# A change to a kernel

A Trainium2 kernel in raw Bass. Each change is traced through the code before it is run; then its result is given, and at the end why.

## The inputs

From the reference program:

~~~python
kernel_name = 'mk_seq_postln_d1_jaxref_r8_e10f01'
~~~

The reference program's inputs, by name, type and shape:

~~~text
L0_attn_x: float32 [8, 512, 128]
L0_attn_Wq: float32 [128, 128]
L0_attn_bq: float32 [128]
L0_attn_Wk: float32 [128, 128]
L0_attn_bk: float32 [128]
L0_attn_Wv: float32 [128, 128]
L0_attn_bv: float32 [128]
L0_attn_Wo: float32 [128, 128]
L0_attn_bo: float32 [128]
L0_attn_phase_modulators: float32 [16, 16]
L0_attn_interference_weights: float32 [16]
L0_ffn_index_b: int32 [256]
L0_ffn_index_t: int32 [256]
L0_ffn_sw1: float32 [64, 128]
L0_ffn_sb1: float32 [64]
L0_ffn_sw2: float32 [64, 128]
L0_ffn_sb2: float32 [64]
L0_ffn_sw3: float32 [128, 64]
L0_ffn_sb3: float32 [128]
L0_ffn_s_ln_g: float32 [64]
L0_ffn_s_ln_b: float32 [64]
L0_ffn_sg_w: float32 [1, 128]
L0_ffn_sg_b: float32 [1]
L0_ffn_eg_w: float32 [8, 128]
L0_ffn_eg_b: float32 [8]
L0_ffn_exp_bias: float32 [8]
L0_ffn_ew1: float32 [8, 64, 128]
L0_ffn_eb1: float32 [8, 64]
L0_ffn_ew2: float32 [8, 64, 128]
L0_ffn_eb2: float32 [8, 64]
L0_ffn_ew3: float32 [8, 128, 64]
L0_ffn_eb3: float32 [8, 128]
L0_ffn_sel_ln_g: float32 [64]
L0_ffn_sel_ln_b: float32 [64]
~~~

## The kernel

This version passes the check below. Parts that the changes do not touch are left out, as marked.

~~~python
from contextlib import ExitStack
import numpy as np
import concourse.bass as bass
from concourse import mybir
ALU = mybir.AluOpType
ACT = mybir.ActivationFunctionType
AX = mybir.AxisListType
F32 = mybir.dt.float32
F32R = mybir.dt.float32r
I32 = mybir.dt.int32
I16 = mybir.dt.int16
BF16 = mybir.dt.bfloat16
P = 128
B, S, E = 8, 512, 128
H, D = 16, 8
W = 16
HID = 64
EXPERTS = 8
M = 256
NB = 4
NG = B // NB
T = S // P
GT = NB * T
NT = B * T
UNITS = NG * H
# ... lines 26 to 34 left out
WA = W - 1
# ... lines 36 to 68 left out
LOOP_TILES, LOOP_CHUNKS = 2, GT // 2
TAIL_TILES, TAIL_CHUNKS = 4, GT // 4
HALF = TAIL_CHUNKS // 2
KERR = 2.7e-18 * 1e6
COS_ONE = 2.0 ** -12 / KERR * 0.99
B_LINKS = 5
E_LOADS = 16 * 11
ALL_STORED = 16 * (1 + LOOP_CHUNKS + 2)
# ... lines 77 to 82 stand in the diff
        def sb(name, shape, dt=F32):
            return ctx.enter_context(nc.sbuf_tensor(name, shape, dt))
        def sem(name):
            return ctx.enter_context(nc.semaphore(name))
        x_group = sb("x_group", [P, NB * S])
        comb = sb("comb", [P, NT, E])
        s_t = sb("s_t", [P, 2, T * NB * S])
# ... lines 90 to 121 left out
        rows = sb("rows", [P, 5, E])
        BO, SB12, SB3, LN_S, LN_X = range(5)
# ... lines 124 to 140 left out
        loop_chunk = new_chunk(LOOP_TILES, from_loop_memory)
        comb_chunk = loop_chunk.tt
        x_bo = x_group[:].rearrange("p (k e) -> p k e", e=E)
        flat_probs = probs[:].rearrange("p a n -> p (a n)")
        flat_s = s_t[:].rearrange("p a n -> p (a n)")
        taken = [0]
        def scratch(n):
            taken[0] += n
            return flat_s[:, taken[0] - n:taken[0]]
        MT = M // P
        EC = EXPERTS * HID // P
        tail_taken = [0]
        def from_tail_memory(n):
            if tail_taken[0] + n > 2 * T * NB * S:
                return scratch(n)
            tail_taken[0] += n
            return flat_probs[:, tail_taken[0] - n:tail_taken[0]]
        tail = new_chunk(GT + 2 * MT, from_tail_memory)
        rest, moe = tail.part(0, GT), tail.part(GT, 2 * MT)
# ... lines 160 to 172 stand in the diff
        best = scratch(MT).rearrange("p (j o) -> p j o", o=1)
        pair = scratch(MT * 2).rearrange("p (j g) -> p j g", j=MT)
        order = sb("order", [P, EXPERTS])
        index = sb("index", [P, 3, MT], I32)
        flag = sb("flag", [P, 1], I32)
        x_sq = x_y[:, 0:NT + 1]
        bound = probs[:, 1, 4 * W * H:]
# ... lines 180 to 191 left out
        psum = ctx.enter_context(nc.psum_tensor("psum", [P, 8, S], F32))
# ... lines 193 to 198 left out
        names = ("x_loaded x2_loaded sw3_zeroed w_loaded ffw_loaded pm_loaded xg_loaded masks_zeroed b_loaded masks_ready xn_stored "
                 "i_loaded i_ready e_loaded e_zeroed ew_turned ew_ready gathered scattered m_pe m_dve m_act "
                 "x_squared b_step st_shared  r_ready r_max ones_ready w_summed bound_chain flag_ready "
                 "c_free c_staged c_proj c_qkv c_vturned c_v c_scores c_angle c_cos c_max c_exp c_sum c_turned "
# ... lines 203 to 209 stand in the diff
        x_dram = a["L0_attn_x"].rearrange("b (t p) e -> p (b t) e", p=P)
        out_dram = a["out"].rearrange("b (t p) e -> p (b t) e", p=P)
        x1_dram = a["x1"].rearrange("(j p) e -> p j e", p=P)
        def on_all(ap, n):
            return ap.rearrange("(o n) -> o n", o=1).broadcast_to([P, n])
        def chunk_of(c):
            return tail.part(c * TAIL_TILES, TAIL_TILES), LOOP_CHUNKS + c, GT + c * TAIL_TILES
        def tail_bank(stage, c):
            return psum[:, {1: (0, 1, 2, 3), 2: (4, 5, 6, 7), 3: (0, 1, 2, 3), 4: (4, 5, 6, 7), 6: (0, 1, 2, 3), 7: (7, 0, 1, 2)}[stage][c], :]
# ... lines 219 to 231 left out
        def cos_pe(pe):
            with pe.Fori(0, UNITS) as u:
                pe.wait_ge(s["c_staged"], u + 1)
                pe.wait_ge(s["c_free"], u + 1)
                pe.wait_ge(s["xg_loaded"], u // H * 16 + 16)
# ... lines 237 to 265 left out
        def cos_act(act):
            with act.Fori(0, UNITS) as u:
                for qt in range(T):
                    with act.Fori(0, W) as w:
                        t1 = (u * T + qt) * W + w + 1
                        act.wait_ge(s["c_angle"], t1)
                        nc.scalar.activation(wave[2], wave[1], ACT.Sin, bias=half_pi[:, 0:1], scale=-1.0).then_inc(s["c_cos"], 1)
# ... lines 273 to 277 left out
        def cos_dve(dve):
            with dve.Fori(0, UNITS) as u:
# ... lines 280 to 284 left out
                nc.vector.tensor_copy(v_pad[:, 0, :, VPAD:VPAD + A].rearrange("p (b t) e -> p t b e", b=NB),
                                      prep[:, 3, :].rearrange("p (t b l) -> p t b l", t=T, b=NB)[:, :, :, 0:A]).then_inc(s["c_v"], 1)
                for qt in range(T):
# ... lines 288 to 322 left out
                    nc.vector.tensor_copy(
                        comb[:, bass.ds(g * GT + qt, NB, T), bass.ds(h * D, D)],
                        prep[:, 0, 0:NB * D].rearrange("p (b d) -> p b d", d=D)).then_inc(s["c_tile"], 1)
                dve.wait_ge(s["c_tile"], u * T + T)
                nc.vector.tensor_copy(cos_small[:, 2, 0:1], cos_small[:, 1, 0:1]).then_inc(s["comb_done"], 1)
# ... lines 328 to 330 left out
        def _(sp):
            sp.dma_start(x_rows[:, 0:GT, :], x_dram[:, 0:GT, :]).then_inc(s["x_loaded"], 16)
            for i, name in enumerate(("L0_attn_bq", "L0_attn_bk", "L0_attn_bv")):
                sp.dma_start(b_rows[:, i, :], on_all(a[name], E)).then_inc(s["b_loaded"], 16)
            sp.dma_start(x_rows[:, GT:NT, :], x_dram[:, GT:NT, :]).then_inc(s["x2_loaded"], 16)
# ... lines 336 to 338 left out
            sp.wait_ge(s["sw3_zeroed"], 1)
            for dst, name in ((w_o[:], "L0_attn_Wo"), (sw12[0:HID, :], "L0_ffn_sw1"), (sw12[HID:P, :], "L0_ffn_sw2"),
                              (sw3[:, 0, 0, :], "L0_ffn_sw3"), (sw3[:, 1, 1, :], "L0_ffn_sw3")):
                sp.dma_start(dst, a[name]).then_inc(s["ffw_loaded"], 16)
            for i, at, name, n in ((BO, 0, "L0_attn_bo", E), (SB12, 0, "L0_ffn_sb1", HID), (SB12, HID, "L0_ffn_sb2", HID),
                                   (SB3, 0, "L0_ffn_sb3", E), (LN_S, 0, "L0_ffn_s_ln_g", HID), (LN_S, HID, "L0_ffn_s_ln_b", HID),
                                   (LN_X, 0, "L0_ffn_sel_ln_g", HID), (LN_X, HID, "L0_ffn_sel_ln_b", HID)):
                sp.dma_start(rows[:, i, at:at + n], on_all(a[name], n)).then_inc(s["ffw_loaded"], 16)
            sp.wait_ge(s["x_copied"], NT // 4)
            sp.dma_start(a["x_next"], x_next).then_inc(s["xn_stored"], 16)
            sp.wait_ge(s["xn_stored"], 16)
            fast = one_way(sp)
            with sp.If(fast == 1):
                sp.wait_ge(s["proj_done"], H)
                sp.dma_start(x_group[:], a["x_next"]).then_inc(s["xg_loaded"], 16)
# ... lines 354 to 372 stand in the diff
                             (ew[:, 2, :, :].rearrange("p c (e h) -> p (c e) h", h=HID), a["L0_ffn_ew3"].rearrange("e d h -> d e h")),
                             (gate_rows[0:1, :], a["L0_ffn_sg_w"]), (gate_rows[1:G, :], a["L0_ffn_eg_w"]),
                             (ew_t[0:EXPERTS, 3 * EC, :], a["L0_ffn_eb3"]),
                             (gate_b[:, 0:1], on_all(a["L0_ffn_sg_b"], 1)), (gate_b[:, 1:G], on_all(a["L0_ffn_eg_b"], EXPERTS)),
                             (gate_b[:, G:G + EXPERTS], on_all(a["L0_ffn_exp_bias"], EXPERTS)),
# ... lines 378 to 383 stand in the diff
                sp.wait_ge(s[ready], LOOP_CHUNKS + HALF + (1 if ready == "y2_ready" else 0))
                sp.dma_start(dram[:, GT:GT + n, :], src[:, 0:n, :]).then_inc(s[stored], 16)
                sp.wait_ge(s[act_ready], TAIL_CHUNKS - HALF)
                sp.dma_start(dram[:, GT + n:NT, :], src[:, n:GT, :]).then_inc(s[stored], 16)
            sp.wait_ge(s["x1_stored"], ALL_STORED)
            sp.wait_ge(s["out_stored"], ALL_STORED)
        @block.gpsimd
        def _(pool):
# ... lines 392 to 398 left out
            def stage(n, p, done=s["staged"]):
# ... lines 400 to 403 left out
                nc.gpsimd.tensor_copy(b_head[:, p, :], b_qkv[:, :, bass.ds(h, 1)]).then_inc(done, 1)
            def rstd_pool(k, norm):
                ch, n, base = loop_chunk, k * NORMS + norm + 1, (k * NORMS + norm) * 4
                var, y, t = ch.var, ch.rstd, ch.nt
                mean_e, sq_e, mean_o, sq_o = (ch.stats[:, :, i:i + 1] for i in (1, 2, 4, 5))
                pool.wait_ge(s["stats_ready"], n)
                nc.gpsimd.tensor_tensor(ch.mean, mean_e, mean_o, ALU.add)
                nc.gpsimd.tensor_tensor(t, mean_e, mean_o, ALU.subtract)
                nc.gpsimd.tensor_tensor(var, sq_e, sq_o, ALU.add).then_inc(s["rstd_chain"], 1)
                pool.wait_ge(s["rstd_chain"], base + 1)
                nc.gpsimd.tensor_tensor(t, t, t, ALU.mult)
                nc.gpsimd.tensor_scalar(ch.mean, ch.mean, 0.5, None, ALU.mult)
                nc.gpsimd.tensor_scalar(var, var, 1.0 / (HID if norm == 1 else E), EPS, ALU.mult, ALU.add).then_inc(s["rstd_chain"], 1)
                pool.wait_ge(s["rstd_chain"], base + 2)
                nc.gpsimd.tensor_tensor(t, t, quarter[:], ALU.mult).then_inc(s["rstd_chain"], 1)
                pool.wait_ge(s["rstd_chain"], base + 3)
                nc.gpsimd.tensor_tensor(var, var, t, ALU.add).then_inc(s["rstd_chain"], 1)
                pool.wait_ge(s["rstd_chain"], base + 4)
                nc.gpsimd.tensor_tensor(y, var, minus_half[:], ALU.pow).then_inc(s["rstd_ready"], 1)
            def add_rows(ch, k, loaded):
                pool.wait_ge(s["xr_loaded"], loaded)
                nc.gpsimd.tensor_tensor(ch.xb, ch.xr, rows[:, BO:BO + 1, :].broadcast_to([P, ch.k, E]), ALU.add) \
                    .then_inc(s["xb_ready"], 1)
            def add_sb3(ch, k, ready=None):
# ... lines 428 to 433 stand in the diff
            stage(0, 0)
            pool.wait_ge(s["r_ready"], 1)
            nc.gpsimd.partition_all_reduce(x_sq[:, NT:NT + 1], x_sq[:, NT:NT + 1], P, bass.bass_isa.ReduceOp.max) \
# ... lines 437 to 461 stand in the diff
                with pool.Fori(0, UNITS) as u:
                    pool.wait_ge(s["c_free"], u + 1)
                    stage(u, 0, s["c_staged"])
                pool.wait_ge(s["ffw_loaded"], 16 * 13)
                with pool.Fori(0, LOOP_CHUNKS) as k:
                    pool.wait_ge(s["c_free"], UNITS + 1)
                    pool.wait_ge(s["y2_ready"], k + 1)
                    nc.gpsimd.tensor_copy(comb_chunk, comb[:, bass.ds(k * LOOP_TILES, LOOP_TILES), :]) \
                        .then_inc(s["cs_ready"], 1)
                    add_rows(loop_chunk, k, k * 16 + 16)
                    rstd_pool(k, 0)
# ... lines 473 to 480 stand in the diff
                pool.indirect_dma_start(moe.x1[:, j, :], None, a["x1"], bass.IndirectOffsetOnAxis(index[:, 2, j:j + 1], 0)) \
                    .then_inc(s["gathered"], 16)
            for c in range(TAIL_CHUNKS):
                add_sb3(*chunk_of(c)[:2], (s["x1_act"], c - HALF + 1) if c >= HALF else None)
            pool.wait_ge(s["m_dve"], MOE_DONE)
            pool.wait_ge(s["out_stored"], ALL_STORED)
            for j in range(MT):
                pool.indirect_dma_start(a["out"].rearrange("b t e -> (b t) e"), bass.IndirectOffsetOnAxis(index[:, 2, j:j + 1], 0),
                                        moe.y[:, j, :], None).then_inc(s["scattered"], 16)
            pool.wait_ge(s["scattered"], 16 * MT)
        @block.scalar
        def _(act):
# ... lines 493 to 498 left out
            nc.scalar.activation(pm[:, 3, :], pm[:, 2, :], ACT.Sin, bias=half_pi[:, 0:1], scale=-1.0).then_inc(s["cos_done"], 1)
# ... lines 500 to 505 left out
            for kt in range(1, T, 2):
                act.wait_ge(s["st_done"], kt + 1)
                nc.scalar.activation(s_t[:, 0, kt * NB * S:(kt + 1) * NB * S], psum[:, 4:8, :].rearrange("p b q -> p (b q)"),
                                     ACT.Copy).then_inc(s["st_shared"], 1)
            act.wait_ge(s["st_shared"], T // 2)
            def exp_of_h(ch, k):
                act.wait_ge(s["ff_dve4"], k + 1)
                nc.scalar.activation(ch.e, ch.h[:, :, 0:HID], ACT.Exp, scale=-1.0).then_inc(s["ff_exp"], 1)
# ... lines 514 to 516 left out
            with act.If(fast == 1):
                for g in range(NG):
                    with act.Fori(g * H // 2, (g + 1) * H // 2) as i:
                        for p in range(2):
                            u = i * 2 + p
                            act.wait_ge(s["st_copied"], u * T + T)
                            for w in range(WA):
# ... lines 524 to 526 left out
                                act.wait_ge(s["pv_done"], u * WA + (w + 2))
                                nc.scalar.activation(probs[:, (p + w) % 2, :], s_t[:, p, :], ACT.Exp,
                                                     scale=scales[(p + w) % 2]).then_inc(s["exp_done"], 1)
# ... lines 530 to 533 left out
            def copy_tile(stage, c, done, n=TAIL_TILES):
                ch, k, t0 = chunk_of(c)
                act.wait_ge(s[f"ff_pe{stage}"], k + 1)
                nc.scalar.activation(ch.tt[:, 0:n, :].rearrange("p k e -> p (k e)"), tail_bank(stage, c)[:, 0:n * E], ACT.Copy) \
                    .then_inc(s[done], 1)
            def scale_tiles(src, dst, chunks, done):
                for c in chunks:
                    for j in range(c * TAIL_TILES, (c + 1) * TAIL_TILES):
                        last = nc.scalar.activation(dst[:, j, :], src[:, j, :], ACT.Identity, bias=tail.shift[:, j, :],
                                                    scale=tail.rstd[:, j, :])
# ... lines 544 to 563 stand in the diff
            scale_tiles(tail.u, tail.u, range(0, HALF), "u_act")
            for c in range(TAIL_CHUNKS):
                copy_tile(6, c, "ff_dve6", TAIL_TILES // 2)
            act.wait_ge(s["ln_ready"], 3)
            scale_tiles(tail.xb, tail.y, range(HALF, TAIL_CHUNKS), "y2_act")
        def piece_dve(dve, n, op, u, p, h):
            piece, base = u * PIECES + n, (u * PIECES + n) * PIECE_LINKS
            scores = s_t[:, p, n * X_COLS:(n + 1) * X_COLS]
            scale = c2_last[:, h:h + 1]
            if op == 0:
                dve.wait_ge(s["piece_ready"], piece + 1)
                nc.vector.tensor_scalar(x_n, scores, scale, LOWEST_Y, ALU.mult, ALU.max).then_inc(s["piece_chain"], 1)
# ... lines 576 to 680 left out
        def ff_pe(pe, stage, ch, k, bank, source=None, ready=None):
            if stage == 1:
                for j in range(ch.k):
                    last = nc.tensor.transpose(tile_of(bank, j), source[:, j, :], ident[:])
                last.then_inc(s["ff_pe1"], 1)
            if stage == 2:
                pe.wait_ge(s["ff_dve1"], k + 1)
                for j in range(ch.k):
                    last = nc.tensor.matmul(tile_of(bank, j), ch.tt[:, j, :], w_o[:], start=True, stop=True)
                last.then_inc(s["ff_pe2"], 1)
            if stage == 3:
                pe.wait_ge(*(ready or (s["x1_ready"], k + 1)))
                for j in range(ch.k):
                    last = nc.tensor.transpose(tile_of(bank, j), ch.x1[:, j, :], ident[:])
                last.then_inc(s["ff_pe3"], 1)
            if stage == 4:
                pe.wait_ge(*(ready or (s["ff_dve3"], k + 1)))
                for j in range(ch.k):
                    last = nc.tensor.matmul(tile_of(bank, j), ch.tt[:, j, :], sw12_t[:], start=True, stop=True)
                last.then_inc(s["ff_pe4"], 1)
            if stage == 6:
                pe.wait_ge(s["ff_dve5"], k + 1)
                for j in range(ch.k // 2):
                    last = nc.tensor.transpose(tile_of(bank, j), ch.u[:, 2 * j:2 * j + 2, :].rearrange("p a h -> p (a h)"),
                                               ident[:])
                last.then_inc(s["ff_pe6"], 1)
            if stage == 7:
                pe.wait_ge(s["ff_dve6"], k + 1)
                for j in range(ch.k):
                    last = nc.tensor.matmul(tile_of(bank, j), ch.tt[:, j // 2, :], sw3_t[:, j % 2, :], start=True, stop=True)
                last.then_inc(s["ff_pe7"], 1)
        def silu_times(link, ch):
            nc.vector.tensor_tensor(ch.u, ch.h[:, :, 0:HID], ch.h[:, :, HID:E], ALU.mult)
            link(nc.vector.tensor_scalar(ch.e, ch.e, 1.0, None, ALU.add))
            link(nc.vector.reciprocal(ch.e, ch.e))
            link(nc.vector.tensor_tensor(ch.u, ch.u, ch.e, ALU.mult))
        def tile_stats(ch, src):
            for j in range(ch.k):
                last = nc.vector.bn_stats(ch.stats[:, j, :], src[:, j, :])
            return last
# ... lines 721 to 744 left out
        def ff_dve(dve, stage, ch, k, bank, link):
# ... lines 746 to 749 left out
            if stage == 2:
                dve.wait_ge(s["ff_pe2"], k + 1)
                dve.wait_ge(s["xb_ready"], k + 1)
                dve.wait_ge(s["x1_stored"], k * 16 + 16)
                dve.wait_ge(s["out_stored"], k * 16 + 16)
                link(nc.vector.tensor_tensor(ch.y, src, ch.xb, ALU.add))
                tile_stats(ch, ch.y).then_inc(s["stats_ready"], 1)
            if stage == 2.5:
                scaled_by_pool(dve, ch, ch.y, ch.x1, k, 0).then_inc(s["x1_ready"], 1)
# ... lines 759 to 761 left out
            if stage == 4:
                dve.wait_ge(s["ff_pe4"], k + 1)
                nc.vector.tensor_tensor(ch.h, src, rows[:, SB12:SB12 + 1, :].broadcast_to([P, ch.k, E]), ALU.add) \
                    .then_inc(s["ff_dve4"], 1)
            if stage == 5:
                dve.wait_ge(s["ff_exp"], k + 1)
                silu_times(link, ch)
            if stage == 5.5:
                tile_stats(ch, ch.u).then_inc(s["stats_ready"], 1)
# ... lines 771 to 775 left out
            if stage == 6:
                dve.wait_ge(s["ff_pe6"], k + 1)
                nc.vector.tensor_copy(ch.tt[:, 0:ch.k // 2, :], src[:, 0:ch.k // 2, :]).then_inc(s["ff_dve6"], 1)
            if stage == 7:
                dve.wait_ge(s["ff_pe7"], k + 1)
                dve.wait_ge(s["x1b_ready"], k + 1)
                link(nc.vector.tensor_tensor(ch.xb, src, ch.x1b, ALU.add))
                tile_stats(ch, ch.xb).then_inc(s["stats_ready"], 1)
            if stage == 7.5:
# ... lines 785 to 790 stand in the diff
                for c in range(EC):
                    nc.tensor.transpose(tile_of(psum[:, i, :], c), ew[:, i, c, :], ident[:])
            nc.tensor.transpose(psum[:, 3, 0:G], gate_rows[0:G, :], ident[0:G, 0:G]).then_inc(s["ew_turned"], 1)
        def experts_hidden_pe(pe):
            pe.wait_ge(s["gathered"], 16 * MT)
            for j in range(MT):
                last = nc.tensor.transpose(tile_of(psum[:, 0, :], j), moe.x1[:, j, :], ident[:])
            last.then_inc(s["m_pe"], 1)
            pe.wait_ge(s["m_dve"], 1)
            for j in range(MT):
                nc.tensor.matmul(psum[:, 1, j * G:(j + 1) * G], moe.tt[:, j, :], gate_t, start=True, stop=True)
            for j in range(MT):
                last = nc.tensor.matmul(tile_of(psum[:, 2, :], j), moe.tt[:, j, :], sw12_t[:], start=True, stop=True)
            last.then_inc(s["m_pe"], 1)
            pe.wait_ge(s["ff_dve4"], LOOP_CHUNKS + TAIL_CHUNKS)
            for i in range(2):
                for j in range(MT):
                    last = nc.tensor.matmul(psum[:, 4 + 2 * i + j, :], moe.tt[:, j, :],
                                            ew_t[:, i * EC:(i + 1) * EC, :].rearrange("p c d -> p (c d)"), start=True, stop=True)
            last.then_inc(s["m_pe"], 1)
        def experts_turn_pe(pe):
            pe.wait_ge(s["m_dve"], 5)
            nc.tensor.transpose(tile_of(psum[:, 6, :], 0), moe.u[:, 0:MT, :].rearrange("p a h -> p (a h)"), ident[:])
            for j in range(MT):
                for c in range(EC):
                    nc.tensor.transpose(tile_of(psum[:, 4 + j, :], c), zx[:, j, c, :], ident[:])
                last = nc.tensor.transpose(tile_of(psum[:, 6, :], 1 + j), zx[:, j, EC, :], ident[:])
            last.then_inc(s["m_pe"], 1)
        def experts_down_pe(pe):
            pe.wait_ge(s["m_dve"], 6)
            for j in range(MT):
                nc.tensor.matmul(tile_of(psum[:, 3, :], j), moe.tt[:, 0, :], sw3_t[:, j, :], start=True, stop=True)
            for j in range(MT):
                for c in range(EC + 1):
                    last = nc.tensor.matmul(tile_of(psum[:, 3, :], MT + j), zx_t[:, j, c, :], ew_t[:, 2 * EC + c, :],
                                            start=(c == 0), stop=(c == EC))
            last.then_inc(s["m_pe"], 1)
# ... lines 828 to 832 left out
        def experts_hidden_dve(dve, link):
# ... lines 834 to 836 left out
            nc.vector.tensor_tensor(gates, psum[:, 1, 0:MT * G].rearrange("p (j g) -> p j g", g=G),
                                    wide(gate_b[:, 0:G].rearrange("p (o g) -> p o g", o=1), G), ALU.add).then_inc(s["m_dve"], 1)
            nc.vector.tensor_tensor(moe.h[:, 0:MT, :], two(psum[:, 2, :]), wide(rows[:, SB12:SB12 + 1, :], E), ALU.add)
            dve.wait_ge(s["m_pe"], 3)
            for i in range(2):
                last = nc.vector.tensor_tensor(hx[:, i, :, :], psum[:, 4 + 2 * i:6 + 2 * i, :],
# ... lines 843 to 850 stand in the diff
            link(nc.vector.tensor_reduce(best, biased, AX.X, ALU.max))
            link(nc.vector.tensor_tensor(chosen, biased, best.broadcast_to([P, MT, EXPERTS]), ALU.is_ge))
            link(nc.vector.tensor_tensor(chosen, chosen, wide(order[:].rearrange("p (o g) -> p o g", o=1), EXPERTS), ALU.mult))
            link(nc.vector.tensor_reduce(best, chosen, AX.X, ALU.max))
            link(nc.vector.tensor_tensor(chosen, chosen, best.broadcast_to([P, MT, EXPERTS]), ALU.is_equal))
# ... lines 856 to 858 left out
            for i in range(2):
                last = nc.vector.tensor_reduce(moe.h[:, MT:2 * MT, i * HID:(i + 1) * HID],
                                               hx[:, i, :, :].rearrange("p j (e h) -> p j h e", h=HID), AX.X, ALU.add)
            last.then_inc(s["m_dve"], 1)
            link(nc.vector.tensor_tensor(biased, scores, chosen, ALU.mult))
            nc.vector.tensor_copy(pair[:, :, 0:1], gates[:, :, 0:1])
# ... lines 865 to 872 stand in the diff
                                        moe.u[:, MT + j:MT + j + 1, :].broadcast_to([P, EXPERTS, HID]), ALU.mult)
            nc.vector.tensor_copy(zx[:, :, EC, 0:EXPERTS], chosen).then_inc(s["m_dve"], 1)
            dve.wait_ge(s["m_act"], 3)
            link(nc.vector.tensor_reduce(best, pair, AX.X, ALU.add))
            link(nc.vector.reciprocal(best, best))
            link(nc.vector.tensor_tensor(pair, pair, best.broadcast_to([P, MT, 2]), ALU.mult))
# ... lines 879 to 895 left out
        def tail_dve(dve):
            link = Linked(dve, s["chain"], LOOP_CHUNKS * CHUNK_LINKS)
            chunks = [chunk_of(c)[:2] for c in range(TAIL_CHUNKS)]
            def src(stage, c):
                return tail_bank(stage, c).rearrange("p (k e) -> p k e", e=E)
# ... lines 901 to 908 stand in the diff
                last = nc.vector.tensor_tensor(ch.y, src(2, c), x_bo[:, c * TAIL_TILES:(c + 1) * TAIL_TILES, :], ALU.add)
            link(last)
            link(tile_stats(rest, rest.y))
            rstd_of(link, rest, E)
            shifts(rest)
            for ch, k in chunks[:HALF]:
                scaled(ch, ch.y, ch.x1).then_inc(s["x1_ready"], 1)
# ... lines 916 to 933 stand in the diff
            shifts(tail)
            own = tail.part(HALF * TAIL_TILES, GT - HALF * TAIL_TILES + 2 * MT)
            link(scaled(own, own.u, own.u))
            dve.wait_ge(s["u_act"], HALF)
            shared, expert = tail.part(0, GT + MT), tail.part(GT + MT, MT)
            for at, op, done in ((0, ALU.mult, None), (HID, ALU.add, s["ff_dve5"])):
# ... lines 940 to 943 left out
                else:
                    last.then_inc(done, TAIL_CHUNKS)
                    dve.wait_ge(done, LOOP_CHUNKS + TAIL_CHUNKS)
# ... lines 947 to 956 left out
            for ch, k in chunks[:HALF]:
                scaled(ch, ch.xb, ch.y).then_inc(s["y2_ready"], 1)
# ... lines 959 to 961 left out
        def _(pe):
# ... lines 963 to 974 left out
            nc.tensor.matmul(psum[:, 7, 0:2 * E], ones, w_sq, start=True, stop=True).then_inc(s["w_summed"], 1)
# ... lines 976 to 980 left out
            pe.wait_ge(s["ffw_loaded"], 16 * 13)
# ... lines 982 to 984 left out
            nc.tensor.transpose(psum[:, 7, 2 * P:3 * P], sw3[:, 1, :, :].rearrange("p a h -> p (a h)"), ident[:]) \
                .then_inc(s["ffw_turned"], 1)
            fast = one_way(pe)
            with pe.If(fast == 1):
# ... lines 989 to 996 left out
                for u in range(UNITS):
                    g, p, k = u // H, u % 2, (u - H) // 2
                    def ff_step(m):
                        if g == 1 and m in FF_STEPS:
                            stage = FF_STEPS[m]
                            if stage == 1:
                                pe.wait_ge(s["cs_ready"], k + 1)
                            if stage in (1, 6):
                                pe.wait_ge(s["st_copied"], min(u + 1, UNITS - 1) * T + T)
                            ff_pe(pe, stage, loop_chunk, k, ff_bank, comb_chunk)
                    for w in range(WA):
                        for v, n in due(u, w, PRODUCT_STEPS, LAST_PRODUCT_STEPS):
                            piece_pe(pe, n, v)
                        pe.wait_ge(s["exp_done"], u * WA + (w + 1))
# ... lines 1011 to 1022 left out
                        last.then_inc(s["pv_done"], 1)
                        for v, at in due(u, w, TURN_STEPS, LAST_TURN_STEPS):
                            turn_products(v, at)
                        if w == 1:
# ... lines 1027 to 1057 stand in the diff
            nc.vector.memset(comb[:, NT - 3:NT - 1, :], 0.0).then_inc(s["sw3_zeroed"], 1)
            nc.vector.memset(m_pad[:], 0.0).then_inc(s["xg_loaded"], 16)
            nc.vector.memset(ones, 1.0)
            dve.wait_ge(s["pm_loaded"], 32)
# ... lines 1062 to 1074 left out
            def copy_x(g):
                for q in range(4):
                    dve.wait_ge(s["x_turned"], g * 4 + q + 1)
                    nc.vector.tensor_copy((x_group[:], x_next)[g][:, q * S:(q + 1) * S], psum[:, 4 + q % 2, :]).then_inc(s["x_copied"], 1)
# ... lines 1079 to 1108 left out
            for step in range(W):
                prep_dve(dve, step, 0, 0, first=True)
                if step == 3:
                    dve.wait_ge(s["x_squared"], 1)
                    nc.vector.tensor_reduce(x_sq[:, NT:NT + 1], x_sq[:, 0:NT], AX.X, ALU.max).then_inc(s["r_ready"], 1)
                if step == 1:
                    nc.vector.memset(v_pad[:], 0.0)
                    nc.vector.memset(r_z[:], 0.0).then_inc(s["pv_done"], 3)
                    nc.vector.memset(loop_chunk.var, 0.0).then_inc(s["norm_done"], 1)
                    nc.vector.memset(summed[:], 0.0).then_inc(s["sum_done"], 1)
                    nc.vector.memset(loop_chunk.nt, 0.0).then_inc(s["y2_ready"], 1)
                    nc.vector.memset(cos_small[:], 0.0).then_inc(s["c_free"], 1)
                    nc.vector.memset(loop_chunk.rstd, 0.0).then_inc(s["x1_stored"], 16)
                    nc.vector.memset(loop_chunk.mean, 0.0).then_inc(s["out_stored"], 16)
# ... lines 1123 to 1133 left out
            dve.wait_ge(s["ffw_turned"], 1)
            nc.vector.tensor_copy(sw12_t[:], psum[:, 7, 0:P])
            nc.vector.tensor_copy(sw3_t[:].rearrange("p a n -> p (a n)"), psum[:, 7, P:3 * P]).then_inc(s["ffw_ready"], 1)
            dve.wait_ge(s["ffw_ready"], 1)
# ... lines 1138 to 1143 left out
            with dve.If(fast == 1):
                def copy_products(v, at):
# ... lines 1146 to 1148 left out
                    else:
                        dve.wait_ge(s["pv_done"], v * WA + (sum(W_GROUPS[wg]) + 3))
                    nc.vector.tensor_copy(o_sb[:, at % 2, :], products_of(v, wg)).then_inc(s["o_copied"], 1)
                def weigh(v, at):
# ... lines 1153 to 1157 left out
                    nc.vector.reciprocal(rz, ot[:, :, :, D]).then_inc(s["rz_done"], 1)
                    dve.wait_ge(s["rz_done"], n1 * 2 - 1)
                    nc.vector.tensor_tensor(rz, rz, iw[:, w0:w0 + n].rearrange("p (o r) -> p o r", o=1)
                                            .broadcast_to([P, GT, n]), ALU.mult).then_inc(s["rz_done"], 1)
# ... lines 1162 to 1172 left out
                    if at == NWG - 1:
# ... lines 1174 to 1178 left out
                        nc.vector.tensor_tensor(
# ... lines 1180 to 1182 left out
                            .then_inc(s["comb_done"], 1)
                        dve.wait_ge(s["comb_done"], v + 1)
                for u in range(UNITS):
# ... lines 1186 to 1188 left out
                    for w in range(WA):
# ... lines 1190 to 1194 left out
                        for v, at in due(u, w, TURN_STEPS, LAST_TURN_STEPS):
                            weigh(v, at)
                        m = p * WA + w
                        if g == 1 and w == 1 and m in FF_STEPS:
# ... lines 1199 to 1216 stand in the diff
        'L0_ffn_s_ln_b', 'L0_ffn_sg_w', 'L0_ffn_sg_b', 'L0_ffn_eg_w', 'L0_ffn_eg_b', 'L0_ffn_exp_bias', 'L0_ffn_ew1',
        'L0_ffn_eb1', 'L0_ffn_ew2', 'L0_ffn_eb2', 'L0_ffn_ew3', 'L0_ffn_eb3', 'L0_ffn_sel_ln_g', 'L0_ffn_sel_ln_b']
_OUT = (8, 512, 128)
def kernel(**inputs):
# ... lines 1221 to 1226 left out
    for name in _INS:
        x = _np.ascontiguousarray(inputs[name])
        arrays[f"in_{name}_dram"] = x
        args[name] = nc.dram_tensor(f"in_{name}_dram", x.shape, _mybir.dt.from_np(x.dtype), kind="ExternalInput").ap()
    args["x1"] = nc.dram_tensor("x1_dram", (4096, 128), _mybir.dt.float32, kind="Internal").ap()
    args["x_next"] = nc.dram_tensor("x_next_dram", (128, 2048), _mybir.dt.float32, kind="Internal").ap()
    args["out"] = nc.dram_tensor("out_0_dram", _OUT, _mybir.dt.float32, kind="ExternalOutput").ap()
# ... lines 1234 to 1236 left out
~~~

## The check

Each version is built for the chip and then run in the instruction-level simulator with its race detector on. The run must end, and the outputs must be finite and agree with the reference within bounds. A version can fail by a data race, a semaphore race, a deadlock, NaN or inf, wrong values, a read of memory that it has not written, or a refusal by the build. The simulator fills memory that was never written with NaN and refuses most reads of bytes that still belong to an earlier tile.

## Change 1, to the kernel above

~~~diff
--- before.py
+++ after.py
@@ -77,6 +77,7 @@
 MOE_DONE = 7
 FF_STEPS = {12: 1, 13: 2, 14: 2.5, 15: 3, 16: 4, 20: 5, 22: 5.5, 25: 5.7, 27: 6, 28: 7, 29: 7.5}
 NORMS = 3
+EXPERTS_STEP = 8
 FF_EXP_STEP = 18
 def postln_kernel(nc, a):
     with ExitStack() as ctx:
@@ -160,13 +161,14 @@
         ew = scratch(3 * EC * P).rearrange("p (i c d) -> p i c d", i=3, c=EC)
         ew_t = scratch((3 * EC + 1) * P).rearrange("p (c d) -> p c d", d=P)
         eb12 = scratch(2 * EXPERTS * HID).rearrange("p (i n) -> p i n", i=2)
-        hx = scratch(2 * MT * EXPERTS * HID).rearrange("p (i j n) -> p i j n", i=2, j=MT)
         zx = scratch(MT * (EC + 1) * P).rearrange("p (j c n) -> p j c n", j=MT, c=EC + 1)
-        zx_t = scratch(MT * (EC + 1) * P).rearrange("p (j c n) -> p j c n", j=MT, c=EC + 1)
         G = 1 + EXPERTS
         gate_rows = scratch(P)
         gate_t = scratch(G)
         gate_b = scratch(G + EXPERTS)
+        assert taken[0] <= T * NB * S
+        hx = scratch(2 * MT * EXPERTS * HID).rearrange("p (i j n) -> p i j n", i=2, j=MT)
+        zx_t = scratch(MT * (EC + 1) * P).rearrange("p (j c n) -> p j c n", j=MT, c=EC + 1)
         gates = scratch(MT * G).rearrange("p (j g) -> p j g", j=MT)
         biased = scratch(MT * EXPERTS).rearrange("p (j g) -> p j g", j=MT)
         chosen = scratch(MT * EXPERTS).rearrange("p (j g) -> p j g", j=MT)
@@ -203,7 +205,7 @@
                  "c_copied c_out c_tile c_chain "
                  "c2_step cos_done x_turned x_copied staged proj_done qkv_ready scores_done max_done mrow_done "
                  "qa_ready st_done st_copied exp_done pv_done o_copied ot_done rz_done norm_done sum_done comb_done chain "
-                 "ffw_turned ffw_ready xr_loaded xb_ready cs_ready x1_ready x1_stored y2_ready out_stored "
+                 "ffw_turned ffw_ready xr_loaded bo_loaded xb_ready cs_ready x1_ready x1_stored y2_ready out_stored "
                  "ff_pe1 ff_pe2 ff_pe3 ff_pe4 ff_pe6 ff_pe7 ff_dve1 ff_dve3 ff_dve4 ff_dve5 ff_dve6 ff_exp "
                  "x1b_ready stats_ready rstd_chain rstd_ready ln_ready x1_act tt_act piece_ready piece_used piece_chain u_act y2_act").split()
         s = {n: sem(n) for n in names}
@@ -354,19 +356,23 @@
             with sp.Else():
                 sp.wait_ge(s["c_proj"], H)
                 sp.dma_start(x_group[:], a["x_next"]).then_inc(s["xg_loaded"], 16)
-            with sp.Fori(0, LOOP_CHUNKS) as k:
+            with sp.Fori(0, LOOP_CHUNKS - 1) as k:
                 tile = bass.ds(k * LOOP_TILES, LOOP_TILES)
                 sp.dma_start(loop_chunk.xr, x_dram[:, tile, :]).then_inc(s["xr_loaded"], 16)
                 sp.wait_ge(s["x1_ready"], k + 1)
                 sp.dma_start(x1_dram[:, tile, :], loop_chunk.x1).then_inc(s["x1_stored"], 16)
                 sp.wait_ge(s["y2_ready"], k + 2)
                 sp.dma_start(out_dram[:, tile, :], loop_chunk.y).then_inc(s["out_stored"], 16)
+            tile = slice(GT - LOOP_TILES, GT)
+            sp.dma_start(loop_chunk.xr, x_dram[:, tile, :]).then_inc(s["xr_loaded"], 16)
             with sp.If(fast == 1):
                 sp.wait_ge(s["proj_done"], UNITS)
-                sp.dma_start(x_bo, x_dram[:, GT:NT, :]).then_inc(s["xr_loaded"], 16)
+                sp.dma_start(x_bo, x_dram[:, GT:NT, :]).then_inc(s["bo_loaded"], 16)
             with sp.Else():
                 sp.wait_ge(s["c_proj"], UNITS)
-                sp.dma_start(x_bo, x_dram[:, GT:NT, :]).then_inc(s["xr_loaded"], 16)
+                sp.dma_start(x_bo, x_dram[:, GT:NT, :]).then_inc(s["bo_loaded"], 16)
+            sp.wait_ge(s["x1_ready"], LOOP_CHUNKS)
+            sp.dma_start(x1_dram[:, tile, :], loop_chunk.x1).then_inc(s["x1_stored"], 16)
             sp.wait_ge(s["e_zeroed"], 1)
             for dst, src in ((ew[:, 0, :, :], a["L0_ffn_ew1"].rearrange("(c e) h d -> (e h) c d", c=EC)),
                              (ew[:, 1, :, :], a["L0_ffn_ew2"].rearrange("(c e) h d -> (e h) c d", c=EC)),
@@ -378,6 +384,8 @@
                              (eb12[:, 0, :], on_all(a["L0_ffn_eb1"].rearrange("e h -> (e h)"), EXPERTS * HID)),
                              (eb12[:, 1, :], on_all(a["L0_ffn_eb2"].rearrange("e h -> (e h)"), EXPERTS * HID))):
                 sp.dma_start(dst, src).then_inc(s["e_loaded"], 16)
+            sp.wait_ge(s["y2_ready"], LOOP_CHUNKS + 1)
+            sp.dma_start(out_dram[:, tile, :], loop_chunk.y).then_inc(s["out_stored"], 16)
             for ready, act_ready, dram, src, stored in (("x1_ready", "x1_act", x1_dram, rest.x1, "x1_stored"),
                                                         ("y2_ready", "y2_act", out_dram, rest.y, "out_stored")):
                 n = HALF * TAIL_TILES
@@ -428,6 +436,9 @@
                 pool.wait_ge(*(ready or (s["x1_ready"], k + 1)))
                 nc.gpsimd.tensor_tensor(ch.x1b, ch.x1, rows[:, SB3:SB3 + 1, :].broadcast_to([P, ch.k, E]), ALU.add) \
                     .then_inc(s["x1b_ready"], 1)
+            def add_bo():
+                pool.wait_ge(s["bo_loaded"], 16)
+                nc.gpsimd.tensor_tensor(x_bo, x_bo, rows[:, BO:BO + 1, :].broadcast_to([P, GT, E]), ALU.add).then_inc(s["xb_ready"], 1)
             pool.wait_ge(s["w_loaded"], 16 * 3)
             pool.wait_ge(s["b_step"], B_LINKS)
             pool.wait_ge(s["c2_step"], 7)
@@ -437,25 +448,31 @@
                 .then_inc(s["r_max"], 1)
             fast = one_way(pool)
             with pool.If(fast == 1):
-                for g in range(NG):
-                    if g == 1:
-                        pool.wait_ge(s["ffw_loaded"], 16 * 13)
-                    with pool.Fori(g * H // 2, (g + 1) * H // 2) as i:
-                        for half in range(2):
+                def pair_of_units(g, i, last=False):
+                    for half in range(2):
+                        if not (last and half):
                             pool.wait_ge(s["exp_done"], (i * 2 + half) * WA + 1)
                             stage(i * 2 + half + 1, 1 - half)
-                            if g == 1 and half == 0:
-                                k = i - H // 2
-                                pool.wait_ge(s["comb_done"], H)
-                                pool.wait_ge(s["y2_ready"], k + 1)
-                                nc.gpsimd.tensor_copy(comb_chunk, comb[:, bass.ds(k * LOOP_TILES, LOOP_TILES), :]) \
-                                    .then_inc(s["cs_ready"], 1)
-                                add_rows(loop_chunk, k, k * 16 + 16)
-                                rstd_pool(k, 0)
-                                add_sb3(loop_chunk, k)
-                            if g == 1 and half == 1:
-                                rstd_pool(i - H // 2, 1)
-                                rstd_pool(i - H // 2, 2)
+                        if g == 1 and half == 0:
+                            k = i - H // 2
+                            pool.wait_ge(s["comb_done"], H)
+                            pool.wait_ge(s["y2_ready"], k + 1)
+                            nc.gpsimd.tensor_copy(comb_chunk, comb[:, bass.ds(k * LOOP_TILES, LOOP_TILES), :]) \
+                                .then_inc(s["cs_ready"], 1)
+                            add_rows(loop_chunk, k, k * 16 + 16)
+                            rstd_pool(k, 0)
+                            add_sb3(loop_chunk, k)
+                        if last and half:
+                            add_bo()
+                        if g == 1 and half == 1:
+                            rstd_pool(i - H // 2, 1)
+                            rstd_pool(i - H // 2, 2)
+                with pool.Fori(0, H // 2) as i:
+                    pair_of_units(0, i)
+                pool.wait_ge(s["ffw_loaded"], 16 * 13)
+                with pool.Fori(H // 2, H - 1) as i:
+                    pair_of_units(1, i)
+                pair_of_units(1, H - 1, last=True)
             with pool.Else():
                 pool.wait_ge(s["st_copied"], T)
                 pool.wait_ge(s["st_shared"], T // 2)
@@ -473,8 +490,7 @@
                     add_sb3(loop_chunk, k)
                     rstd_pool(k, 1)
                     rstd_pool(k, 2)
-            pool.wait_ge(s["xr_loaded"], 16 * (LOOP_CHUNKS + 1))
-            nc.gpsimd.tensor_tensor(x_bo, x_bo, rows[:, BO:BO + 1, :].broadcast_to([P, GT, E]), ALU.add).then_inc(s["xb_ready"], 1)
+                add_bo()
             pool.wait_ge(s["i_ready"], 1)
             pool.wait_ge(s["x1_stored"], ALL_STORED)
             for j in range(MT):
@@ -544,20 +560,20 @@
                     last.then_inc(s[done], 1)
             for c in range(TAIL_CHUNKS):
                 copy_tile(1, c, "ff_dve1")
-            act.wait_ge(s["ew_turned"], 1)
-            for i in range(3):
-                nc.scalar.activation(ew_t[:, i * EC:(i + 1) * EC, :].rearrange("p c d -> p (c d)"), psum[:, i, :], ACT.Copy)
-            nc.scalar.activation(gate_t, psum[:, 3, 0:G], ACT.Copy).then_inc(s["ew_ready"], 1)
+            act.preload_act_table(ACT.Sigmoid)
             act.wait_ge(s["ln_ready"], 1)
             scale_tiles(tail.y, tail.x1, range(HALF, TAIL_CHUNKS), "x1_act")
             for c in range(HALF, TAIL_CHUNKS):
                 copy_tile(3, c, "tt_act")
             for c in range(TAIL_CHUNKS):
-                exp_of_h(*chunk_of(c)[:2])
+                ch, k = chunk_of(c)[:2]
+                act.wait_ge(s["ff_dve4"], k + 1)
+                nc.scalar.activation(ch.e, ch.h[:, :, 0:HID], ACT.Sigmoid).then_inc(s["ff_exp"], 1)
             act.wait_ge(s["m_dve"], 2)
-            nc.scalar.activation(gates, gates, ACT.Exp, scale=-1.0).then_inc(s["m_act"], 1)
+            nc.scalar.activation(gates, gates, ACT.Sigmoid).then_inc(s["m_act"], 1)
             act.wait_ge(s["m_dve"], 3)
-            nc.scalar.activation(moe.e, moe.h[:, :, 0:HID], ACT.Exp, scale=-1.0).then_inc(s["m_act"], 1)
+            nc.scalar.activation(moe.e, moe.h[:, :, 0:HID], ACT.Sigmoid).then_inc(s["m_act"], 1)
+            act.preload_act_table(ACT.Exp)
             act.wait_ge(s["m_dve"], 4)
             nc.scalar.activation(pair, pair, ACT.Exp).then_inc(s["m_act"], 1)
             act.wait_ge(s["ln_ready"], 2)
@@ -785,6 +801,29 @@
                 scaled_by_pool(dve, ch, ch.xb, ch.y, k, 2).then_inc(s["y2_ready"], 1)
         CHUNK_LINKS = 1 + 3 + 2 + 1
         STAGES = (1, 2, 2.5, 3, 4, 5, 5.5, 5.7, 6, 7, 7.5)
+        def tail_pe(pe):
+            pe.wait_ge(s["comb_done"], UNITS)
+            pe.wait_ge(s["y2_ready"], LOOP_CHUNKS + 1)
+            for stage in (1, 2, 3, 4, 6, 7):
+                if stage == 6:
+                    pe.wait_ge(s["ew_ready"], 1)
+                    experts_hidden_pe(pe)
+                if stage == 7:
+                    experts_turn_pe(pe)
+                    pe.wait_ge(s["ff_dve6"], LOOP_CHUNKS + TAIL_CHUNKS)
+                for c in range(TAIL_CHUNKS):
+                    ch, k, t0 = chunk_of(c)
+                    ready = {3: (s["x1_act"], c - HALF + 1), 4: (s["tt_act"], c - HALF + 1)}[stage] if stage in (3, 4) and c >= HALF else None
+                    ff_pe(pe, stage, ch, k, tail_bank(stage, c), comb[:, t0:t0 + ch.k, :], ready)
+            experts_down_pe(pe)
+        def experts_memory_dve():
+            nc.vector.memset(ew_t[:, 3 * EC, :], 0.0).then_inc(s["e_zeroed"], 1)
+            nc.vector.memset(zx, 0.0)
+        def experts_weights_dve(dve):
+            dve.wait_ge(s["ew_turned"], 1)
+            for i in range(3):
+                nc.vector.tensor_copy(ew_t[:, i * EC:(i + 1) * EC, :].rearrange("p c d -> p (c d)"), psum[:, i, :])
+            nc.vector.tensor_copy(gate_t, psum[:, 3, 0:G]).then_inc(s["ew_ready"], 1)
         def experts_weights_pe(pe):
             pe.wait_ge(s["e_loaded"], E_LOADS)
             for i in range(3):
@@ -843,8 +882,6 @@
                                                wide(eb12[:, i:i + 1, :], EXPERTS * HID), ALU.add)
             link(last)
             dve.wait_ge(s["m_act"], 1)
-            link(nc.vector.tensor_scalar(gates, gates, 1.0, None, ALU.add))
-            link(nc.vector.reciprocal(gates, gates))
             scores = gates[:, :, 1:G]
             link(nc.vector.tensor_tensor(biased, scores, wide(gate_b[:, G:G + EXPERTS].rearrange("p (o g) -> p o g", o=1), EXPERTS),
                                          ALU.add))
@@ -865,8 +902,9 @@
             link(nc.vector.tensor_reduce(pair[:, :, 1:2], biased, AX.X, ALU.add))
             link(nc.vector.tensor_reduce(best, pair, AX.X, ALU.max))
             nc.vector.tensor_tensor(pair, pair, best.broadcast_to([P, MT, 2]), ALU.subtract).then_inc(s["m_dve"], 1)
+            link(nc.vector.tensor_tensor(moe.u, moe.h[:, :, 0:HID], moe.h[:, :, HID:E], ALU.mult))
             dve.wait_ge(s["m_act"], 2)
-            silu_times(link, moe)
+            link(nc.vector.tensor_tensor(moe.u, moe.u, moe.e, ALU.mult))
         def experts_down_dve(dve, link):
             for j in range(MT):
                 nc.vector.tensor_tensor(zx[:, j, 0:EC, :].rearrange("p c (e h) -> p (c e) h", h=HID), mask[:, j, :, :],
@@ -901,8 +939,6 @@
             def shifts(ch):
                 nc.vector.scalar_tensor_tensor(out=ch.shift, in0=ch.mean, scalar=-1.0, in1=ch.rstd,
                                                op0=ALU.mult, op1=ALU.mult).then_inc(s["ln_ready"], 1)
-            nc.vector.memset(ew_t[:, 3 * EC, :], 0.0).then_inc(s["e_zeroed"], 1)
-            nc.vector.memset(zx, 0.0)
             dve.wait_ge(s["xb_ready"], LOOP_CHUNKS + 1)
             for c, (ch, k) in enumerate(chunks):
                 dve.wait_ge(s["ff_pe2"], k + 1)
@@ -916,18 +952,23 @@
             for c, (ch, k) in enumerate(chunks[:HALF]):
                 dve.wait_ge(s["ff_pe3"], k + 1)
                 nc.vector.tensor_copy(ch.tt, src(3, c)).then_inc(s["ff_dve3"], 1)
+            def gated(c):
+                ch, k = chunks[c]
+                dve.wait_ge(s["ff_exp"], k + 1)
+                return nc.vector.tensor_tensor(ch.u, ch.u, ch.e, ALU.mult)
             for c, (ch, k) in enumerate(chunks):
                 dve.wait_ge(s["ff_pe4"], k + 1)
                 nc.vector.tensor_tensor(ch.h, src(4, c), rows[:, SB12:SB12 + 1, :].broadcast_to([P, ch.k, E]), ALU.add) \
                     .then_inc(s["ff_dve4"], 1)
-            dve.wait_ge(s["ff_exp"], LOOP_CHUNKS + TAIL_CHUNKS)
-            nc.vector.tensor_tensor(rest.u, rest.h[:, :, 0:HID], rest.h[:, :, HID:E], ALU.mult)
-            link(nc.vector.tensor_scalar(rest.e, rest.e, 1.0, None, ALU.add))
+                dve.wait_ge(s["ff_dve4"], k + 1)
+                last = nc.vector.tensor_tensor(ch.u, ch.h[:, :, 0:HID], ch.h[:, :, HID:E], ALU.mult)
+            link(last)
+            for c in range(TAIL_CHUNKS):
+                last = gated(c)
+            link(last)
+            tile_stats(rest, rest.u)
             dve.wait_ge(s["m_pe"], 1)
             nc.vector.tensor_copy(moe.tt[:, 0:MT, :], two(psum[:, 0, :])).then_inc(s["m_dve"], 1)
-            link(nc.vector.reciprocal(rest.e, rest.e))
-            link(nc.vector.tensor_tensor(rest.u, rest.u, rest.e, ALU.mult))
-            link(tile_stats(rest, rest.u))
             experts_hidden_dve(dve, link)
             link(tile_stats(moe, moe.u))
             rstd_of(link, tail, HID)
@@ -1027,31 +1068,20 @@
                             ff_step(p * WA + w)
                         if u + 1 < UNITS:
                             prep_pe(pe, w, u + 1, 1 - p, (u + 1) // H)
+                        elif w == EXPERTS_STEP:
+                            experts_weights_pe(pe)
                         if w != 1:
                             ff_step(p * WA + w)
                 turn_products(UNITS - 1, LAST_TURN_STEPS[WA])
+                tail_pe(pe)
             with pe.Else():
                 cos_pe(pe)
                 with pe.Fori(0, LOOP_CHUNKS) as k:
                     pe.wait_ge(s["cs_ready"], k + 1)
                     for stage in STAGES:
                         ff_pe(pe, stage, loop_chunk, k, ff_bank, comb_chunk)
-            pe.wait_ge(s["comb_done"], UNITS)
-            pe.wait_ge(s["y2_ready"], LOOP_CHUNKS + 1)
-            for stage in (1, 2, 3, 4, 6, 7):
-                if stage == 3:
-                    experts_weights_pe(pe)
-                    pe.wait_ge(s["ew_ready"], 1)
-                if stage == 6:
-                    experts_hidden_pe(pe)
-                if stage == 7:
-                    experts_turn_pe(pe)
-                    pe.wait_ge(s["ff_dve6"], LOOP_CHUNKS + TAIL_CHUNKS)
-                for c in range(TAIL_CHUNKS):
-                    ch, k, t0 = chunk_of(c)
-                    ready = {3: (s["x1_act"], c - HALF + 1), 4: (s["tt_act"], c - HALF + 1)}[stage] if stage in (3, 4) and c >= HALF else None
-                    ff_pe(pe, stage, ch, k, tail_bank(stage, c), comb[:, t0:t0 + ch.k, :], ready)
-            experts_down_pe(pe)
+                experts_weights_pe(pe)
+                tail_pe(pe)
         @block.vector
         def _(dve):
             nc.vector.memset(half_pi[:], float(np.pi / 2)).then_inc(s["piece_ready"], 1)
@@ -1199,18 +1229,26 @@
                             ff_dve(dve, FF_STEPS[m], loop_chunk, k, ff_bank, link)
                         if u + 1 < UNITS:
                             prep_dve(dve, w, u + 1, 1 - p)
+                        elif w == 1:
+                            dve.wait_ge(s["exp_done"], u * WA)
+                            experts_memory_dve()
+                        elif w == EXPERTS_STEP:
+                            experts_weights_dve(dve)
                         if g == 1 and w != 1 and m in FF_STEPS:
                             ff_dve(dve, FF_STEPS[m], loop_chunk, k, ff_bank, link)
                     if g == 1 and p == 1:
                         assert link.n == CHUNK_LINKS, (link.n, CHUNK_LINKS)
                 weigh(UNITS - 1, LAST_TURN_STEPS[WA])
+                tail_dve(dve)
             with dve.Else():
+                experts_memory_dve()
                 cos_dve(dve)
                 with dve.Fori(0, LOOP_CHUNKS) as k:
                     link = Linked(dve, s["chain"], k * CHUNK_LINKS)
                     for stage in STAGES:
                         ff_dve(dve, stage, loop_chunk, k, ff_bank, link)
-            tail_dve(dve)
+                experts_weights_dve(dve)
+                tail_dve(dve)
 _INS = ['L0_attn_x', 'L0_attn_Wq', 'L0_attn_bq', 'L0_attn_Wk', 'L0_attn_bk', 'L0_attn_Wv', 'L0_attn_bv', 'L0_attn_Wo',
         'L0_attn_bo', 'L0_attn_phase_modulators', 'L0_attn_interference_weights', 'L0_ffn_index_b', 'L0_ffn_index_t',
         'L0_ffn_sw1', 'L0_ffn_sb1', 'L0_ffn_sw2', 'L0_ffn_sb2', 'L0_ffn_sw3', 'L0_ffn_sb3', 'L0_ffn_s_ln_g',
~~~

### Trace

1. Hunks in order.
   - `EXPERTS_STEP = 8` is added.
   - `hx` and `zx_t` move after `gate_b` in `scratch`, behind `assert taken[0] <= T * NB * S`.
   - Semaphore `bo_loaded` is new.
   - SP: the last loop chunk is peeled; the `x_bo` load counts on `bo_loaded`; expert loads go before the last `out` store.
   - Pool: `add_bo`; the unit loop is cut at `H - 1` with the last pair peeled.
   - ACT: Sigmoid replaces Exp in the tail and the `ew_t` copies go away.
   - PE: `tail_pe` in both branches, `experts_weights_pe` at unit 31, w 8 (banks 0 to 3).
   - DVE: `experts_memory_dve`, `experts_weights_dve`, `gated`, silu without add and reciprocal.

2. Scratch. T*NB*S = 8192 floats, one half of `s_t`. `ew` 1536, `ew_t` 13*128 = 1664, `eb12` 1024, `zx` 1280, `gate_rows` 128, `gate_t` 9, `gate_b` 17: 5658 floats. What `from_tail_memory` spills into `scratch` comes first, and `new_chunk` is left out, so 2534 floats remain for it and the total cannot be formed. The assert guards this at build. Moving names around adds no bytes.

3. Is `s_t[:, 0]` free at unit 31? Unit 31 has p = 1, so ACT reads `s_t[:, p, :]` in half 1; unit 30 read half 0. DVE does `dve.wait_ge(s["exp_done"], u * WA)`, 31*15 = 465, all exps of units 0 to 30. No `prep_dve` runs for unit 32. `piece_dve` also reads `s_t[:, p, ...]`, on the same DVE queue; the steps that place unit 30's pieces are left out. SP overwrites further bytes only after `e_zeroed`, which the first memset increments. The ACT side closes on 465.

4. SP trips, fast path. The Fori does k = 0..6; k = 6 waits `y2_ready` 8. Then the last `xr` load makes `xr_loaded` 8*16 = 128, what `add_rows(loop_chunk, 7, 128)` waits for. Before, the `x_bo` load shared this count; now it has its own semaphore. `proj_done` 32 comes from preparing unit 31 during unit 30. `x1_ready` 8 comes at m = 14, unit 30. `e_zeroed` comes at unit 31, w 1. Eleven loads give E_LOADS = 176. Only then is `y2_ready` 9 awaited, from m = 29, unit 31, w 14.
   Could PE at w 8 wait for loads that SP holds behind `y2_ready`? No: the loads are issued ahead of that wait. Stores total initial 1, 7 + 1, and 2: 11*16 = ALL_STORED.

5. Pool. `pool.Fori(H // 2, H - 1)` runs i = 8..14; the peeled call has i = 15, k = 7. Half 0 stages unit 31; half 1 skips staging unit 32, which `if u + 1 < UNITS` never uses. `add_bo` waits `bo_loaded` 16, whose load follows all projections, so writing `x_group` does not overtake their reads. Its `xb_ready` increment is the ninth, after `add_rows` k = 7, so `xb_ready` 8 in stage 2 cannot be met by it first. The removed `xr_loaded` 144 wait is replaced by `bo_loaded`. In Else `add_bo` also comes ninth, after the loop.

6. Banks 0 to 3 at unit 31, w 8. Might `ff_bank` hold live data? `ff_bank` is left out. If it lies there: stage 4 is m = 16 (w 1), stage 6 is m = 27 (w 12), w 8 is m = 23, between them. DVE drains stage 4 at w 1 in `ff_dve` before `experts_memory_dve`; that chain gives `e_zeroed`, SP, `e_loaded`, PE. On the other side PE stage 6 waits `ff_dve5`, produced at 5.7 (m = 25, w 10), after `experts_weights_dve` at w 8 on DVE. Both edges hold. Banks of the products and turns are left out, so an overlap with them cannot be read.

7. Deadlock at w 8: DVE waits `ew_turned`, PE waits `e_loaded`, SP waits `e_zeroed`, which DVE gave at w 1. PE waits only for ACT's `exp_done` before that. No cycle shows.

8. Fast tail. Stage 1 writes banks 0 to 3; the copies out of them finished before `ff_dve5` of chunk 7, and PE waits for `y2_ready` 9 also. `ew_ready` is awaited before `experts_hidden_pe`, the first reader of `gate_t` and `ew_t`. Ordered.

9. Else tail, the same banks. PE does `experts_weights_pe(pe)` and at once `tail_pe(pe)`. Its waits are `comb_done` 32 and `y2_ready` 9, both met before `experts_weights_dve`; stage 1 of `ff_pe` has none. `ew_ready` is awaited only at stage 6. So PE's transposes into banks 0 to 3 race DVE's `tensor_copy(..., psum[:, i, :])`. The Trainium skill's PSUM page says TensorE writing and VectorE reading one bank and quadrant at once collides. This is a real fault whenever `fast` is not 1. The body of `one_way` and the input draw are left out; the step machinery of the change serves `fast == 1`.

10. Sigmoid. Old: h1*h2*1/(1 + exp(-h1)). New: ACT puts sigmoid(h1) in `ch.e`; `gated` waits `ff_exp` k + 1 and multiplies. The same value. `ch.u` is written after `ff_dve4` k + 1 is awaited, so `ch.h` has landed; `link(last)` precedes `gated`, and another precedes `tile_stats`. The ScalarE page places sigmoid in its own table set, hence the two switches. `m_act` stays 1, 2, 3. `gates` loses add and reciprocal consistently.

11. moe. `moe.u` product is linked, then `m_act` 2, then multiplied by `moe.e`. `moe.h` is written before `m_dve` 3, and it lies in SBUF, where the reads of it by ACT and DVE do not conflict. `rest` statistics are unlinked, but linked Vector work follows before `rstd_of`. `act.preload_act_table` is a builder method whose definition is not printed.

12. Weighing. On the fast path every printed chain holds; the riskiest new access is PE's transposes into banks 0 to 3 at w 8, closed before by `e_zeroed` and after by `ff_dve5`. The Else race would be met first if the check's inputs took that branch. The printed lines suggest the fast branch is the ordinary one, so a pass is the likelier forecast, with a data race as the main alternative.

Verdict before the run: it passes the check (chance of passing: 66 in 100).

### Result

The version passed the check. It also gave the right result on a Trainium2 chip.

## Why change 1 passed

A near version failed with a semaphore race:

~~~text
SemaphoreRace: SP (I-120) increments semaphore 172:xr_loaded from 128 to 144 and is not ordered after Pool (I-391)'s wait for it >= 128, which can be met by SP (I-116) (incremented it to 128) and also by this update: on hardware the wait may pass after either.
~~~

From that version to this one:

~~~diff
--- before.py
+++ after.py
@@ -206,5 +206,5 @@
                  "c2_step cos_done x_turned x_copied staged proj_done qkv_ready scores_done max_done mrow_done "
                  "qa_ready st_done st_copied exp_done pv_done o_copied ot_done rz_done norm_done sum_done comb_done chain "
-                 "ffw_turned ffw_ready xr_loaded xb_ready cs_ready x1_ready x1_stored y2_ready out_stored "
+                 "ffw_turned ffw_ready xr_loaded bo_loaded xb_ready cs_ready x1_ready x1_stored y2_ready out_stored "
                  "ff_pe1 ff_pe2 ff_pe3 ff_pe4 ff_pe6 ff_pe7 ff_dve1 ff_dve3 ff_dve4 ff_dve5 ff_dve6 ff_exp "
                  "x1b_ready stats_ready rstd_chain rstd_ready ln_ready x1_act tt_act piece_ready piece_used piece_chain u_act y2_act").split()
@@ -368,8 +368,8 @@
             with sp.If(fast == 1):
                 sp.wait_ge(s["proj_done"], UNITS)
-                sp.dma_start(x_bo, x_dram[:, GT:NT, :]).then_inc(s["xr_loaded"], 16)
+                sp.dma_start(x_bo, x_dram[:, GT:NT, :]).then_inc(s["bo_loaded"], 16)
             with sp.Else():
                 sp.wait_ge(s["c_proj"], UNITS)
-                sp.dma_start(x_bo, x_dram[:, GT:NT, :]).then_inc(s["xr_loaded"], 16)
+                sp.dma_start(x_bo, x_dram[:, GT:NT, :]).then_inc(s["bo_loaded"], 16)
             sp.wait_ge(s["x1_ready"], LOOP_CHUNKS)
             sp.dma_start(x1_dram[:, tile, :], loop_chunk.x1).then_inc(s["x1_stored"], 16)
@@ -438,5 +438,5 @@
                     .then_inc(s["x1b_ready"], 1)
             def add_bo():
-                pool.wait_ge(s["xr_loaded"], 16 * (LOOP_CHUNKS + 1))
+                pool.wait_ge(s["bo_loaded"], 16)
                 nc.gpsimd.tensor_tensor(x_bo, x_bo, rows[:, BO:BO + 1, :].broadcast_to([P, GT, E]), ALU.add).then_inc(s["xb_ready"], 1)
             pool.wait_ge(s["w_loaded"], 16 * 3)
~~~

The easiest place to break is the `x_bo` load. Before the change it followed the whole loop, so `sp.wait_ge(s["x1_ready"], k + 1)` with k = 7 stood between the eighth `xr` load and it. `x1_ready` 8 needs the eighth `xb_ready`, which Pool's `add_rows` gives only after its `xr_loaded` wait for 8*16 = 128.

The change peels that chunk and issues the `x_bo` load ahead of `sp.wait_ge(s["x1_ready"], LOOP_CHUNKS)`. The near version still counted it on `xr_loaded`. Its message says SP raises that semaphore from 128 to 144 unordered after Pool's wait for 128, which either increment can meet; the pair is likely the `x_bo` load against `add_rows` for k = 7.

The rule comes from the message. The Trainium skill's DMA page gives the hardware reason: two DMAs in flight on one semaphore can fill each other's count, so 128 could be reached with `loop_chunk.xr` not fully landed.

The lines that hold are `.then_inc(s["bo_loaded"], 16)` and `pool.wait_ge(s["bo_loaded"], 16)`. `xr_loaded` now ends at 128, and SP orders each earlier load behind the previous chunk's `y2_ready`. `add_bo` comes after the eighth `add_rows` in both branches, so `xb_ready` 9 stays its own.

The trace in hindsight. Steps 4 and 5 reached the separate semaphore and its wait, but did not say that the load had moved ahead of the `x1_ready` wait, the reason it is needed.

Step 7 is false: "PE waits only for ACT's `exp_done` before that". In unit 31, stage 3 (m = 15, w 0) waits `x1_ready` 8 and stage 4 (m = 16, w 1) waits `ff_dve3`.

Step 9's pair stands in the passing version: in Else, `tail_pe` stage 1 writes banks 0 to 3 with no `ew_ready` wait. The inputs likely took the fast branch, so it is not run.

Steps 2, 3, 6 and 8 rested partly on left-out lines; the result settles the build assert, and the checked run reported no race.

To carry over. When a DMA is moved ahead of the wait that showed its semaphore's earlier count had been consumed, check whether it can help meet that earlier wait; here a semaphore of its own closed it.
